# A change to a kernel

A Trainium2 kernel in raw Bass. Each change is traced through the code before it is run; then its result is given, and at the end why.

## The inputs

From the reference program:

~~~python
kernel_name = 'mk_decoder_postln_d2_seqx_r4_a55b09'
~~~

The reference program's inputs, by name, type and shape:

~~~text
x: float32 [4, 1024, 256]
ctx_1024: float32 [4, 77, 256]
L0_attn_rel_pos: float32 [1]
L0_attn_Wq: float32 [256, 256]
L0_attn_Wk: float32 [256, 256]
L0_attn_Wv: float32 [256, 256]
L0_attn_Wo: float32 [256, 256]
L0_xattn_W_out: float32 [256, 256]
L0_xattn_b_out: float32 [256]
L0_ffn_router_w: float32 [256, 64]
L0_ffn_router_b: float32 [64]
L0_ffn_w1: float32 [64, 256, 64]
L0_ffn_b1: float32 [64, 64]
L0_ffn_w2: float32 [64, 64, 256]
L0_ffn_b2: float32 [64, 256]
L0_ffn_sw1: float32 [2, 256, 512]
L0_ffn_sb1: float32 [2, 512]
L0_ffn_sw2: float32 [2, 512, 256]
L0_ffn_sb2: float32 [2, 256]
L1_attn_w_q: float32 [64, 256]
L1_attn_w_k: float32 [64, 256]
L1_attn_w_v: float32 [64, 256]
L1_attn_w_o: float32 [256, 64]
L1_attn_gate: float32 [1]
L1_attn_memory: float32 [64, 64]
L1_attn_memory_norm: float32 [64]
L1_xattn_W_q: float32 [256, 256]
L1_xattn_W_k: float32 [256, 256]
L1_xattn_W_v: float32 [256, 256]
L1_xattn_W_o: float32 [256, 256]
L1_xattn_b_o: float32 [256]
L1_ffn_router_w: float32 [8, 256]
L1_ffn_w_gate: float32 [8, 512, 256]
L1_ffn_w_up: float32 [8, 512, 256]
L1_ffn_w_down: float32 [8, 256, 512]
~~~

## The kernel

This version passes the check below. Parts that the changes do not touch are left out, as marked.

~~~python
from contextlib import ExitStack
import numpy as np
import concourse.bass as bass
from concourse import mybir
F32 = mybir.dt.float32
ALU = mybir.AluOpType
ACT = mybir.ActivationFunctionType
AX = mybir.AxisListType
P = 128
NB, SEQ, DM = 4, 1024, 256
NT = NB * SEQ
KC = DM // P
CTX = 77
XH, XD = 16, 16
VW = XD + 1
QH = 4 * CTX
RH, RD = 8, 32
MEM = 64
STEPS = SEQ // P
LN_EPS = 1e-5
CLIP = 1e-6
E0, H0, HS, ES = 64, 64, 512, 2
E1, H1, K1 = 8, 512, 2
K0 = 8
# ... lines 25 to 27 left out
CLEAR = 16
UNITS = ES * HS // P
TOTAL = STEPS * UNITS
# ... lines 31 to 33 left out
CAP = NT + P
ROW = DM + 4
class Banks:
    def __init__(self, jobs, rings, uses):
        self.place, turn = {}, {r: 0 for r in rings}
        for job, ring in jobs:
            k = rings[ring][turn[ring] % len(rings[ring])]
            turn[ring] += 1
            self.place[job] = (k, uses.get(k, 0))
            uses[k] = uses.get(k, 0) + 1
def take(nc, sems, name):
    sems.append(nc.alloc_semaphore(name))
    return sems[-1]
class Shared:
    def __init__(self, nc, sems):
        self.full = {k: take(nc, sems, f"full{k}") for k in ("w", 0, 1, 2, 3)}
        self.free = {k: take(nc, sems, f"free{k}") for k in ("w", 0, 1, 2, 3)}
        self.uses = {}
        self.dve_step, self.pool_step = Count(take(nc, sems, "dve_step")), Count(take(nc, sems, "pool_step"))
        self.turned, self.ready = take(nc, sems, "turned"), take(nc, sems, "ready")
class Count:
    def __init__(self, sem):
        self.sem, self.n = sem, 0
class SharedExperts:
    def __init__(self, nc, ctx, sems):
        def sb(name, shape):
            return ctx.enter_context(nc.sbuf_tensor(f"shared_{name}", shape, F32))
        self.wide = ctx.enter_context(nc.psum_tensor("wide", [P, 4, 512], F32))
        self.sw2, self.sw1 = sb("sw2", [P, UNITS, DM]), sb("sw1", [P, KC, ES * HS])
        self.sx, self.sh, self.sb1 = sb("sx", [P, 2, KC, NB * P]), sb("sh", [P, 2, NB * P]), sb("sb1", [P, UNITS])
        self.sw1_in, self.sw2_in, self.sb1_in = (take(nc, sems, f"shared_{n}_in") for n in ("sw1", "sw2", "sb1"))
        self.sx_in = [take(nc, sems, f"shared_sx_in{k}") for k in range(2)]
        self.full, self.done = take(nc, sems, "shared_full"), take(nc, sems, "shared_done")
        self.out_full = take(nc, sems, "shared_out_full")
    def load_rows(self, sp, src_t, s):
        for b in range(NB):
            at = b * SEQ + s * P
            sp.dma_start(self.sx[:, s % 2, :, b * P:(b + 1) * P],
                         src_t[:, at:at + P].rearrange("(c p) n -> p c n", p=P)).then_inc(self.sx_in[s % 2], 16)
    def inward(self, nc, pe, n, sp_h):
        s, u = n // UNITS, n % UNITS
        if n == 0:
            pe.wait_ge(self.sw1_in, 16 * ES)
        if u == 0:
            pe.wait_ge(self.sx_in[s % 2], 64 * (s // 2 + 1))
        if n:
            pe.wait_ge(self.done, n)
        for c in range(KC):
            ins = nc.tensor.matmul(sp_h, self.sw1[:, c, u * P:(u + 1) * P], self.sx[:, s % 2, c], start=c == 0,
                                   stop=c == KC - 1)
        ins.then_inc(self.full, 1)
    def activate(self, nc, act, n, sp_h):
        if n == 0:
            act.wait_ge(self.sb1_in, 16)
        act.wait_ge(self.full, n + 1)
        nc.scalar.activation(self.sh[:, n % 2], sp_h, ACT.Silu, bias=self.sb1[:, n % UNITS:n % UNITS + 1])\
            .then_inc(self.done, 1)
    def outward(self, nc, pe, n, sp_y):
        u = n % UNITS
        if n == 0:
            pe.wait_ge(self.sw2_in, 16)
        pe.wait_ge(self.done, n + 1)
        for b in range(NB):
            ins = nc.tensor.matmul(sp_y[b // 2][:, b % 2 * DM:(b % 2 + 1) * DM], self.sh[:, n % 2, b * P:(b + 1) * P],
                                   self.sw2[:, u], start=u == 0 and b % 2 == 0, stop=u == UNITS - 1,
                                   skip_group_check=True)
        if u == UNITS - 1:
            ins.then_inc(self.out_full, 1)
class Step:
    def __init__(self, eng, link):
        self.eng, self.link = eng, link
    def __call__(self, ins):
        self.link.n += 1
        ins.then_inc(self.link.sem, 1)
        self.eng.wait_ge(self.link.sem, self.link.n)
class Rest:
    def __init__(self, nc, ctx, link):
        self.nc, self.link, self.begun = nc, link, False
        self.ones = ctx.enter_context(nc.sbuf_tensor("rest_ones", [P, 2, NB], F32))
    def __call__(self, pool):
        step = Step(pool, self.link)
        if not self.begun:
            self.begun = True
            step(self.nc.gpsimd.memset(self.ones[:], 1.0))
        step(self.nc.gpsimd.tensor_tensor(self.ones[:, 1], self.ones[:, 0], self.ones[:, 0], ALU.pow))
WIDE = ("ret", "mx", "sc")
MARKS = ("ln1", "ln2", "res", "top", "put", "sig", "late", "unit")
def steady(sequence):
    order = []
    for n in range(STEPS + max(ahead for _, ahead, _ in sequence)):
        for stage, ahead, part in sequence:
            if 0 <= n - ahead < STEPS:
                order.append((stage, n - ahead, part))
    return order
def with_units(order):
    behind = {("wout", STEPS - 1, 1): 2, ("x2t", STEPS - 1, 1): 1, ("rt", STEPS - 1, 0): 2, ("rank", STEPS - 1, 0): 1,
              ("b2", STEPS - 1, 1): 2}
    out, unit = [], 0
    for job in order:
        out.append(job)
        for _ in range(behind.get(job, 0)):
            out.append(("unit", unit, 0))
            unit += 1
    assert unit == UNITS
    return out
def with_late(order):
    behind = [("x0t", 0, 1), ("sig", 0, 0), ("tri", 0, 1), ("num", 0, 1), ("ct", 0, 0), ("wo", 0, 1)]
    for i in range(4):
        behind += [("q", i, 1), ("mx", i, 1), ("mx", i, 3), ("num", i + 1, 1)]
    out = []
    for job in order:
        out.append(job)
        if job in behind:
            out.append(("late", STEPS * K0 + 1 - len(behind) + behind.index(job), 0))
    return out
def bank_jobs(order):
    return [(job, "wide" if job[0] in WIDE else "narrow") for job in order if job[0] not in MARKS]
SEQUENCE0 = [
    ("wo", 1, 0), ("wo", 1, 1), ("put", 3, 0), ("v", 0, 0), ("v", 0, 1), ("ln1", 1, 0),
    ("wout", 2, 0), ("wout", 2, 1), ("cwt", 3, 0), ("put", 3, 1), ("qk", 0, 0), ("x1t", 1, 0), ("x1t", 1, 1),
    ("mx", 1, 0), ("ln2", 2, 0), ("qk", 0, 1), ("b2", 3, 0), ("b2", 3, 1), ("mx", 1, 1), ("res", 1, 0), ("put", 3, 2),
    ("qk", 0, 2), ("x2t", 2, 0), ("x2t", 2, 1), ("mx", 1, 2), ("put", 3, 3), ("qk", 0, 3), ("mx", 1, 3), ("put", 3, 4),
    ("kt", 0, 0), ("ret", 0, 0), ("kt", 0, 1), ("put", 3, 5), ("mt", 1, 0), ("rt", 2, 0), ("put", 3, 6), ("put", 3, 7),
    ("sc", 1, 0), ("mix", 0, 0), ("top", 2, 0), ("ret", 0, 1), ("pv", 1, 0), ("sc", 1, 1), ("mix", 0, 1), ("up", 0, 0),
    ("rank", 2, 0), ("sc", 1, 2), ("pv", 1, 1), ("sc", 1, 3), ("pv", 1, 2), ("pv", 1, 3),
]
SEQUENCE1 = [
    ("x1t", 2, 0), ("x1t", 2, 1), ("wout", 3, 0), ("wout", 3, 1), ("q", 2, 0), ("rank", 4, 0), ("q", 2, 1),
    ("ln2", 3, 0), ("put", 4, 0), ("lqk", 1, 0), ("mx", 2, 0), ("lv", 1, 0), ("sig", 1, 0), ("x2t", 3, 0),
    ("mx", 2, 1), ("x2t", 3, 1), ("kvt", 1, 0), ("rt", 3, 0), ("mx", 2, 2), ("tri", 1, 0), ("tri", 1, 1),
    ("mx", 2, 3), ("num", 1, 0), ("num", 1, 1), ("top", 3, 0), ("mt", 2, 0), ("up", 1, 0),
    ("sc", 2, 0), ("ct", 1, 0), ("x0t", 0, 0), ("x0t", 0, 1),
    ("sc", 2, 1), ("wo", 1, 0), ("wo", 1, 1), ("pv", 2, 0),
    ("sc", 2, 2), ("ln1", 1, 0), ("pv", 2, 1), ("sc", 2, 3), ("pv", 2, 2), ("pv", 2, 3),
]
def attention_phase(nc, sems, shared, layer, d, src, src_t, dst, dst_t, experts, prefetch, lists, slots, weights, page_ends,
                    spare=None, route=None, block=None,
                    over=(), kept=(), late_on_pool=None, late_on_vector=None, units=None):
    first = layer == 0
    order = with_units(steady(SEQUENCE0)) if first else with_late(steady(SEQUENCE1))
# ... lines 174 to 176 left out
    E = experts
    R, K = (R0, K0) if first else (R1, K1)
    TS = NB * P
    with ExitStack() as ctx:
        def sb(name, shape, dt=F32):
            return ctx.enter_context(nc.sbuf_tensor(f"{name}_{layer}", shape, dt))
        def sem(name):
            return take(nc, sems, f"{name}_{layer}")
        wide = units.wide
        psum = {k: ctx.enter_context(nc.psum_tensor(f"bank{k}_{layer}", [P, 512], F32)) for k in range(4)}
# ... lines 187 to 225 left out
        before = sb("before", [P, P])
# ... lines 227 to 319 left out
        def filled(eng, job):
            k, use = plan.place[job]
            eng.wait_ge(full[k], use + 1)
            return psum[k]
        def emptied(eng, job):
            k, use = plan.place[job]
            eng.wait_ge(free[k], use + 1)
        def empties(ins, job):
            ins.then_inc(free[plan.place[job][0]], 1)
        def col(t):
            return t.rearrange("(c p) n -> p c n", p=P)
        def blanks(i):
            most = [(NB * P * K0 * (n + 1) // R0 + E - 1) // CLEAR + 1 for n in range(STEPS)]
            return range(most[i - 1] if i else 0, most[i])
        def clearing(n):
            if n < 3:
                return [(0, at) for at in blanks(0)[n * 2:(n + 1) * 2]]
            return [(n - 2, at) for at in blanks(n - 2)] if n - 2 < STEPS else []
# ... lines 338 to 356 left out
        READY = 31
        POOL_READY = 5 if first else 2
        def begin_here(eng):
            for of_before, count in over:
                eng.wait_ge(of_before, count)
        @block.sync
        def _(sp):
            def load(i):
                span = slice(i * P, (i + 1) * P)
                if kept:
                    of_rows, count = kept[i]
                    sp.wait_ge(of_rows, count)
                sp.dma_start(x[:, i % 2], src[:, span, :].rearrange("b s n -> s b n")).then_inc(x_in[i % 2], 16)
            def load_t(i):
                span = slice(i * P, (i + 1) * P)
                if first:
                    for b in range(NB):
                        sp.dma_start(xt[:, i % 2, :, b * P:(b + 1) * P],
                                     src_t[b, :, span].rearrange("(c p) n -> p c n", p=P)).then_inc(xt_in[i % 2], 16)
# ... lines 376 to 386 left out
            for n in range(STEPS + 3 if first else 0):
# ... lines 388 to 392 left out
                if 0 <= n - 3 < STEPS:
                    emptied(sp, ("b2", n - 3, 0))
                    emptied(sp, ("b2", n - 3, 1))
                    sp.dma_start(out_rows[(n - 3) * P:(n - 2) * P], x2s[:]).then_inc(sent_rows[0], 16)
                if 0 < n and n + 1 < STEPS:
                    filled(sp, ("x1t", n - 1, 0))
                    filled(sp, ("x1t", n - 1, 1))
# ... lines 400 to 412 left out
                if n == STEPS - 1:
                    filled(sp, ("v", n, 1))
                    filled(sp, ("qk", n, 3))
                    sp.dma_start(units.sw2[:], d["sw2"].rearrange("e (c p) n -> p (e c) n", p=P)).then_inc(units.sw2_in, 16)
                    filled(sp, ("up", n, 0))
                    for e in range(ES):
                        sp.dma_start(units.sw1[:, :, e * HS:(e + 1) * HS],
# ... lines 420 to 441 left out
                    sp.dma_start(out_rows[i * P:(i + 1) * P], x2[:, i % 2]).then_inc(sent_rows[i % 2], 16)
            for k, done in enumerate(sent_rows):
                sp.wait_ge(done, 16 * len(range(k, STEPS, len(sent_rows))))
            if first:
                sp.wait_ge(sent_cols, 64 * STEPS)
                sp.wait_ge(sent_place, 16 * STEPS)
                sp.wait_ge(sent_cw, 16 * STEPS)
        @block.gpsimd
        def _(pool):
            step = Step(pool, shared.pool_step)
            def norm_scale(which, i):
                var, mean = mv[:, which, :, 1], mv[:, which, :, 0]
                pool.wait_ge(mv_done[which], 2 * (i + 1))
                step(nc.gpsimd.tensor_tensor(rs[:, which, 0], var, eps[:], ALU.add))
                nc.gpsimd.tensor_tensor(rs[:, which, 2], mean, minus[:], ALU.mult)
                step(nc.gpsimd.tensor_tensor(rs[:, which, 1], rs[:, which, 0], half[:], ALU.pow))
                nc.gpsimd.tensor_tensor(rs[:, which, 3], rs[:, which, 2], rs[:, which, 1], ALU.mult)\
                    .then_inc(rstd[which], 1)
            begin_here(pool)
            nc.gpsimd.memset(half[:], -0.5)
            nc.gpsimd.memset(minus[:], -1.0)
            nc.gpsimd.memset(eps[:], LN_EPS).then_inc(pool_ready, 1)
            nc.gpsimd.memset(peak[:], 0.0).then_inc(pool_ready, 1)
            if first:
                nc.gpsimd.memset(zero[:], 0.0).then_inc(pool_ready, 1)
            pool.wait_ge(pool_ready, POOL_READY - (2 if first else 0))
            if not first:
                for n in range(LATE, LATE + 3):
                    late_on_pool(pool, n)
            pool.wait_ge(consts, 16 * len(loads))
            if first:
                for n in range(ES):
                    nc.gpsimd.tensor_tensor(b2[:], b2[:], sb2[0:E, n], ALU.add).then_inc(pool_ready, 1)
                    pool.wait_ge(pool_ready, POOL_READY - 1 + n)
            for stage, i, part_no in order:
                if stage == "late":
                    late_on_pool(pool, i)
                if stage == "ln1":
                    norm_scale(0, i)
                if stage == ("res" if first else "ln1"):
                    pool.wait_ge(x1_done, NB * (i + 1))
                    if i >= ahead:
                        emptied(pool, ("wout", i - ahead, 1))
                    nc.gpsimd.tensor_tensor(x1b[:, i % ahead], x[:, i % 2], bout[:].unsqueeze(1).broadcast_to([P, NB, DM]), ALU.add)\
                        .then_inc(x1b_done, 1)
                if stage == "ln2":
                    norm_scale(1, i)
                if stage == "put" and first and i < STEPS - 1:
                    if part_no == 0:
                        pool.wait_ge(slot_done, i + 1)
# ... lines 492 to 495 left out
                    for k in range(at, at + 4):
                        pool.indirect_dma_start(
                            out=lists, out_offset=bass.IndirectOffsetOnAxis(ap=slots[:, b, i, k:k + 1], axis=0),
                            in_=z2[i % 3][:, b, :], in_offset=None).then_inc(scattered[i % 3], 16)
                if stage == "put" and not first:
                    pool.wait_ge(slot_done, i + 1)
                    for b in range(NB):
# ... lines 503 to 511 left out
        def _(act):
            def move(out, in_, job):
                empties(nc.scalar.activation(out, in_, ACT.Copy), job)
            begin_here(act)
            if not first:
                act.wait_ge(consts, 16 * len(loads))
                nc.scalar.activation(small[:, 0:1], gate[:], ACT.Exp, scale=-1.0).then_inc(gate_exp, 1)
            for job in order:
# ... lines 520 to 529 left out
                if stage in ("x0t", "x1t", "x2t"):
                    out = {"x0t": xt, "x1t": x1t, "x2t": x2t}[stage]
                    ps = filled(act, job)
                    if stage == "x2t" and first and i:
                        act.wait_ge(sent_cols, 64 * i)
                    move(out[:, :, p * 2 * P:(p + 1) * 2 * P].rearrange("p c (b n) -> p b c n", b=2),
# ... lines 536 to 569 left out
                if stage == "ln2":
                    act.wait_ge(rstd[1], i + 1)
                    if not first and i >= 2:
                        act.wait_ge(scattered[i % 2], 16 * NB * K1 * (i // 2))
                        act.wait_ge(sent_rows[i % 2], 16 * (i // 2))
# ... lines 575 to 579 left out
        def _(dve):
            step = Step(dve, shared.dve_step)
            made = [0]
            def make(ins):
                made[0] += 1
                ins.then_inc(ready, 1)
                dve.wait_ge(ready, made[0])
            def norm_sums(which, job, z, residual):
                stage, i, p = job
                if first or stage == "wout":
                    of = slice(2 * p, 2 * p + 2)
                    numbers = (2 * p, 2 * p + 1)
                else:
                    of = slice(p, NB, 2)
                    numbers = (p, p + 2)
                ps = filled(dve, job)
                empties(nc.vector.tensor_tensor(z[:, of], ps[:].rearrange("p (b n) -> p b n", b=2), residual[:, of],
                                                ALU.add), job)
                emptied(dve, job)
                nc.vector.bn_stats(stats[:, which, numbers[0]], z[:, numbers[0]])
                step(nc.vector.bn_stats(stats[:, which, numbers[1]], z[:, numbers[1]]))
                nc.vector.bn_aggr(mv[:, which, numbers[0]], stats[:, which, numbers[0]])
                nc.vector.bn_aggr(mv[:, which, numbers[1]], stats[:, which, numbers[1]]).then_inc(mv_done[which], 1)
            begin_here(dve)
            if first:
                nc.vector.memset(state[:], 0.0).then_inc(state_done, 1)
                make(nc.vector.memset(total[:], 0.0))
            else:
                make(nc.vector.memset(state[:], 0.0))
                make(nc.vector.memset(v[:], 1.0))
            make(nc.vector.memset(vals[:], 0.0))
            make(nc.vector.memset(ones[:], 0.0))
            if not first:
                for n in range(LATE, LATE + 3):
                    late_on_vector(dve, n)
            dve.wait_ge(consts, 16 * len(loads))
            make(nc.vector.tensor_reduce(mask2[:], head_mask[:].rearrange("p (m h) -> p h m", h=2), AX.X, ALU.add))
            make(nc.vector.tensor_reduce(sel_at[:], ident[:].rearrange("p (r n) -> p n r", r=4)[:, 0:4], AX.X, ALU.add))
            make(nc.vector.tensor_copy(sel[:], sel_at[:].unsqueeze(2).broadcast_to([P, 4, CTX])))
            make(nc.vector.memset(ones_row[:], 1.0))
            make(nc.vector.memset(base[:], 0.0))
            make(nc.vector.memset(counts[:], 0.0))
            if first:
                make(nc.vector.reciprocal(scale_qk[:, 2:4], scale_qk[:, 0:2]))
                make(nc.vector.tensor_scalar(scale_qk[:, 2:4], scale_qk[:, 2:4], float(RD) ** -0.5, None, ALU.mult))
                for g in range(2):
                    make(nc.vector.tensor_scalar(state_mask[:, g].rearrange("p r n -> p (r n)"), block_mask[:],
                                                 decay_s[:, g:g + 1], None, ALU.mult))
            else:
                dve.wait_ge(gate_exp, 1)
                make(nc.vector.tensor_scalar(small[:, 1:2], small[:, 0:1], 1.0, None, ALU.add))
                make(nc.vector.reciprocal(small[:, 2:3], small[:, 1:2]))
                make(nc.vector.tensor_scalar(mixw[:, 0:1], small[:, 2:3], -1.0, 1.0, ALU.mult, ALU.add))
# ... lines 633 to 659 left out
            for job in order:
                stage, i, p = job
                if stage == "late":
                    late_on_vector(dve, i)
                if stage == "qk":
                    ps = filled(dve, job)
# ... lines 666 to 668 left out
                if stage == "ret":
                    ps = filled(dve, job)
                    empties(nc.vector.tensor_tensor(
                        prob[:, p].rearrange("p (m n) -> p m n", n=P), ps[:].rearrange("p r (m n) -> p (r m) n", n=P),
                        causal[:].unsqueeze(1).broadcast_to([P, 16, P]), ALU.mult), job)
                if stage == "up" and first:
                    ps = filled(dve, job)
                    added = ps[:, 0:NB * 2 * RD].rearrange("p (b g n) -> p b g n", b=NB, g=2)
# ... lines 677 to 693 left out
                if stage == "tri":
                    ps = filled(dve, job)
                    empties(nc.vector.tensor_tensor(tri[:, p], ps[:, 0:2 * P].rearrange("p (b n) -> p b n", b=2),
                                                    causal[:].unsqueeze(1).broadcast_to([P, 2, P]), ALU.mult), job)
                if stage == "num":
                    ps = filled(dve, job)
                    two = ps[:, 0:4 * (MEM + 1)].rearrange("p (b a n) -> p b a n", b=2, a=2)
# ... lines 701 to 710 left out
                    nc.vector.tensor_tensor(comb[:, p:NB:2], part[:, p, 0], part[:, p, 1], ALU.add)\
                        .then_inc(comb_done, 1)
                if stage == "up" and not first:
                    ps = filled(dve, job)
                    if i:
                        emptied(dve, ("up", i - 1, 0))
                    empties(nc.vector.tensor_tensor(state[:, :, 0:MEM + 1], state[:, :, 0:MEM + 1],
                                                    ps[:, 0:2 * (MEM + 1)].rearrange("p (b n) -> p b n", b=2),
# ... lines 719 to 722 left out
                if stage == "wout":
# ... lines 724 to 731 left out
                    norm_sums(1, job, z2[i % ago], x1b[:, i % ahead])
                if stage == "mx":
                    ps = filled(dve, job)
                    if i == 0:
# ... lines 736 to 759 left out
                if stage == "top":
# ... lines 761 to 765 left out
                    step(nc.vector.reciprocal(tsum[:, 1], tsum[:, 0]))
                if stage == "top" and first:
                    for b in range(NB):
                        ins = nc.vector.match_replace(rest[:, b], top8[:, b], ex[:, b], -1.0)
# ... lines 770 to 780 left out
                    ins.then_inc(mask_done, 1)
                if stage == "top" and not first:
                    for b in range(NB):
                        ins = nc.vector.max_index(top_u[:, b], top8[:, b], ex[:, b])
# ... lines 785 to 847 left out
        def _(pe):
            mm, tr = nc.tensor.matmul, nc.tensor.transpose
            def take_bank(job):
                k, use = plan.place[job]
                if use:
                    pe.wait_ge(free[k], use)
                return psum[k]
            def fills(ins, job):
                ins.then_inc(full[plan.place[job][0]], 1)
            def quarter(r):
                return slice(32 * r, 32 * (r + 1))
            def toks(b):
                return slice(b * P, (b + 1) * P)
# ... lines 861 to 875 left out
            for job in order:
# ... lines 877 to 938 left out
                if stage == "up" and first:
# ... lines 940 to 949 left out
                    fills(ins, job)
                if stage == "wo" and first:
                    emptied(pe, ("mix", i, p))
                    for bb in range(2):
# ... lines 954 to 986 left out
                if stage == "tri":
                    pe.wait_ge(sig_done, i + 1)
                    for b in range(2):
                        for h in range(2):
# ... lines 991 to 993 left out
                            if b:
                                fills(ins, (stage, i, h))
                if stage == "num":
                    if i:
                        emptied(pe, ("up", i - 1, 0))
                    emptied(pe, ("kvt", i, 0))
                    for h in range(2):
                        emptied(pe, ("tri", i, h))
                    wide_n = 2 * (MEM + 1)
                    for b in range(2):
# ... lines 1004 to 1007 left out
                        for h in range(2):
                            ins = mm(outs[h][:, b * wide_n:b * wide_n + MEM + 1], tri[:, h, b], v[:, 2 * b + h],
                                     start=False, stop=True, skip_group_check=True)
                            if b:
                                fills(ins, (stage, i, h))
                if stage == "up" and not first:
                    for b in range(2):
                        for h in range(2):
# ... lines 1016 to 1018 left out
                if stage == "ct":
# ... lines 1020 to 1023 left out
                    fills(ins, job)
                if stage == "wo" and not first:
                    emptied(pe, ("ct", i, 0))
                    for b in range(2):
# ... lines 1028 to 1033 left out
                if stage == "q":
# ... lines 1035 to 1038 left out
                    fills(ins, job)
                if stage == "mx":
                    if first:
                        emptied(pe, ("x1t", i, p // 2))
# ... lines 1043 to 1050 left out
                if stage == "mt":
                    emptied(pe, ("mx", i, NB - 1))
                    for b in range(NB):
                        ins = tr(out[:, toks(b)], peak[:, b], ident[:])
# ... lines 1055 to 1103 left out
                    pe.wait_ge(cw_done, i + 1)
                    for b in range(NB):
                        ins = tr(out[0:E, toks(b)], cw[:, b], ident[:])
                    fills(ins, job)
                if stage == "b2":
                    emptied(pe, ("cwt", i, 0))
                    for bb in range(2):
                        ins = mm(out[:, bb * DM:(bb + 1) * DM], cwt[:, toks(2 * p + bb)], b2[:], start=True, stop=True)
                    fills(ins, job)
        if first:
            put_of = [(scattered[k], 16 * NB * K0 * len(range(k, STEPS - 1, 3))) for k in range(3)]
            over = [(sent_rows[0], 16 * STEPS), (sent_cols, 64 * STEPS), (sent_place, 16 * STEPS),
                    (sent_cw, 16 * STEPS), (slot_done, STEPS), put_of[2]]
            over += [(blank[k], 16 * len(blanks(k))) for k in range(STEPS)]
            return over, put_of[:2], (slot_done, STEPS)
        return ([(sent_rows[k], 16 * len(range(k, STEPS, 2))) for k in range(2)] + [(slot_done, STEPS)],
                [(scattered[k], 16 * NB * K1 * len(range(k, STEPS, 2))) for k in range(2)])
PAGES_OF_STEP = [(NB * P * K0 * (s + 1)) // R0 + E0 - 1 for s in range(STEPS)]
LATE = STEPS * K0 - 24
AHEAD = 3
FIRST_UNITS = 20
PLAN_BEHIND = UNITS + 4
def feed_order():
    begun = -(-PAGES_OF_STEP[0] // 4)
    order, unit, eighth, weigh, to_send = [], [UNITS], [0], [0], []
    def units(n):
        for _ in range(n):
            if unit[0] <= TOTAL:
                order.append(("unit", unit[0]))
                if to_send:
                    order.append(("send", to_send.pop()))
                if unit[0] and unit[0] % UNITS == 0:
                    order.append(("base", unit[0] // UNITS - 1))
                    to_send.append(unit[0] // UNITS - 1)
                unit[0] += 1
    def sums(n):
        for _ in range(n):
            if eighth[0] < STEPS * K0:
                order.append(("sum", eighth[0]))
                if eighth[0] >= K0 and eighth[0] % K0 == 4:
                    order.append(("norm", eighth[0] // K0 - 1))
                eighth[0] += 1
    def weights(n):
        for _ in range(n):
            if weigh[0] < 6 * STEPS:
                order.append(("weigh", weigh[0]))
                weigh[0] += 1
    units(FIRST_UNITS)
    for j in range(QUADS0):
        order.append(("quad", j))
        if to_send:
            order.append(("send", to_send.pop()))
        if j < begun:
            if j:
                weights(1)
            units(0 if j % 3 == 0 else 1)
        else:
            weights(1)
            units(1 if j % 2 else 0)
        if j >= begun + 2:
            sums(1)
    while unit[0] <= TOTAL:
        units(1)
        sums(1)
    if to_send:
        order.append(("send", to_send.pop()))
    sums(STEPS * K0)
    return [job for job in order if job[0] not in ("sum", "norm") or job < (job[0], (LATE - 5) // K0 if job[0] == "norm" else LATE)]
def feed_phase(nc, sems, shared_sems, d, w1, w_in, lists, page_ends, results, slots, weights, last_x2, last_slots, src, src_t, dst,
               spare, route, block, over, put_before, placed,
               sums_memory, experts):
    I32 = mybir.dt.int32
    QUADS, NX, NW1, NW2, NY, NG, NA = QUADS0, 3, 2, 3, 2, 4, 2
    order = feed_order()
    with ExitStack() as ctx:
        def sb(name, shape, dt=F32):
            return ctx.enter_context(nc.sbuf_tensor(f"e_{name}", shape, dt))
        def sem(name):
            return take(nc, sems, f"e_{name}")
        def bank(name):
            return ctx.enter_context(nc.psum_tensor(f"e_{name}", [P, 512], F32))
        sp_h, sp_y, hp = experts.wide[:, 0], [experts.wide[:, 1], experts.wide[:, 2]], experts.wide[:, 3]
        xp = ctx.enter_context(nc.psum_tensor("e_xp", [P, 2, 512], F32))
        yp = ctx.enter_context(nc.psum_tensor("e_yp", [P, 2, 512], F32))
# ... lines 1188 to 1225 left out
        summed = sem("summed")
        weighed = sem("weighed")
        routed_in = sem("routed_in")
        stats_done, mv_done, ve_done, rstd = sem("stats_done"), sem("mv_done"), sem("ve_done"), sem("rstd")
# ... lines 1230 to 1236 left out
        PLANNED = 8
        by_step = src.rearrange("(b s) n -> s b n", b=NB)
        out_by_step = dst.rearrange("(b s) n -> s b n", b=NB)
        def begin_here(eng):
            for of_before, count in over:
                eng.wait_ge(of_before, count)
        def rows_of(dram, j):
            return dram[4 * j * R0:4 * (j + 1) * R0, :].rearrange("(h a p) n -> p h a n", h=2, a=2)
        def scale(pool, s):
            pool.wait_ge(mv_done, s + 1)
            nc.gpsimd.tensor_tensor(mv[:, s % 2, :, 2], mv[:, s % 2, :, 1], eps[:], ALU.add).then_inc(ve_done, 1)
            pool.wait_ge(ve_done, s + 1)
            nc.gpsimd.tensor_tensor(mv[:, s % 2, :, 3], mv[:, s % 2, :, 2], half[:], ALU.pow).then_inc(rstd, 1)
        def store(pool, s):
            pool.wait_ge(out_done, s + 1)
            pool.dma_start(out_by_step[s * P:(s + 1) * P], acc[s % NA]).then_inc(stored[s % NA], 16)
        def load_base(pool, s):
            pool.wait_ge(base_sent, 16 * (s + 1))
            if s >= NA:
                pool.wait_ge(stored[s % NA], 16 * (s // NA))
            pool.dma_start(acc[s % NA], out_by_step[s * P:(s + 1) * P]).then_inc(acc_in[s % NA], 16)
        def gather(pool, c):
# ... lines 1259 to 1262 left out
            if k == 1:
                load_base(pool, s)
            if s >= 1 and k == 4:
                scale(pool, s - 1)
            if s >= 1 and k == 7:
                store(pool, s - 1)
            if c:
# ... lines 1270 to 1277 left out
        def add_up(dve, n):
# ... lines 1279 to 1284 left out
            if k == 0:
                dve.wait_ge(weighed, 6 * (s + 1))
            for b in range(NB):
                ins = nc.vector.scalar_tensor_tensor(out=acc[s % NA][:, b], in0=picked[:, n % NG, b],
# ... lines 1289 to 1304 left out
        def norm(dve, n):
            dve.wait_ge(rstd, n + 1)
            for b in range(NB):
                ins = nc.vector.tensor_scalar(acc[n % NA][:, b], acc[n % NA][:, b], mv[:, n % 2, b, 0:1],
                                              mv[:, n % 2, b, 3:4], ALU.subtract, ALU.mult)
            ins.then_inc(out_done, 1)
        def late_on_pool(pool, n):
            if n + AHEAD < STEPS * K0:
                gather(pool, n + AHEAD)
            elif n == STEPS * K0 - 1:
                scale(pool, STEPS - 1)
            elif n == STEPS * K0:
                store(pool, STEPS - 1)
        def late_on_vector(dve, n):
            if n < STEPS * K0:
                add_up(dve, n)
            else:
                norm(dve, STEPS - 1)
            if n < STEPS * K0 and n % K0 == 4:
                norm(dve, n // K0 - 1)
        @block.sync
        def _(sp):
            def load_quad(j):
                if j >= NX:
                    sp.wait_ge(x_full, j - NX + 1)
                sp.dma_start(x[:, j % NX], rows_of(lists, j)).then_inc(x_in[j % NX], 16)
            def store_quad(j):
                sp.wait_ge(y_done, j + 1)
                sp.dma_start(rows_of(results, j), y[:, j % NY]).then_inc(sent[j % NY], 16)
            def load_rows(s):
                if s:
                    sp.wait_ge(base_sent, 16 * s)
                sp.dma_start(base, by_step[s * P:(s + 1) * P]).then_inc(base_in, 16)
            def send_base(s):
                sp.wait_ge(sy_used, s + 1)
                sp.dma_start(out_by_step[s * P:(s + 1) * P], base).then_inc(base_sent, 16)
            def load_w2(h):
                sp.dma_start(w2[h * H0:(h + 1) * H0, :, 0:DM], d["w2"].rearrange("(e p) n -> p e n", p=H0))\
                    .then_inc(w2_in, 16)
            begin_here(sp)
            for a, b in loads2:
                sp.dma_start(a, b).then_inc(consts2, 16)
            load_rows(0)
            def load_route(s):
                sp.dma_start(routed[:], route[s].rearrange("a p n -> p a n")).then_inc(routed_in, 16)
            load_route(0)
            shared = 2
            for kind, n in order:
                if kind == "quad":
                    if n == 0:
                        for of_before, count in put_before:
                            sp.wait_ge(of_before, count)
                        sp.wait_ge(put, 16 * NB * K0)
                        for j in range(NX):
                            load_quad(j)
                    if n + NX < QUADS:
                        load_quad(n + NX)
                    if n:
                        store_quad(n - 1)
                if kind == "weigh" and n % 6 == 0 and n:
                    sp.wait_ge(weighed, n - 1)
                    load_route(n // 6)
                if kind == "unit" and n and n % UNITS == 0 and shared < STEPS:
                    sp.wait_ge(experts.full, n)
                    experts.load_rows(sp, src_t, shared)
                    shared += 1
                    if n == UNITS:
                        load_w2(0)
                        load_w2(1)
                if kind == "send":
                    send_base(n)
                    if n + 1 < STEPS:
                        load_rows(n + 1)
            store_quad(QUADS - 1)
            for n in range(NY):
                sp.wait_ge(sent[n], 16 * len(range(n, QUADS, NY)))
            sp.wait_ge(base_sent, 16 * STEPS)
        @block.gpsimd
        def _(pool):
            of_last, count = placed
# ... lines 1385 to 1396 left out
            for of_before, count in put_before:
                pool.wait_ge(of_before, count)
            for c in range(LATE + AHEAD):
                gather(pool, c)
        @block.scalar
        def _(act):
            def move(out, in_):
                return nc.scalar.activation(out, in_, ACT.Copy)
            def turn_out(j):
                act.wait_ge(x_full, j + 1)
                move(xt[:, j % 2].rearrange("p h a c n -> p h (a c n)"), xp[:]).then_inc(xt_done, 1)
            def rows_out(j):
                if j >= NY:
                    act.wait_ge(sent[j % NY], 16 * (j // NY))
                act.wait_ge(y_full, j + 1)
                move(y[:, j % NY].rearrange("p h a n -> p h (a n)"), yp[:]).then_inc(y_done, 1)
            for kind, n in order:
                if kind == "unit" and n < TOTAL:
                    experts.activate(nc, act, n, sp_h[:])
                if kind == "quad":
                    if n == 0:
                        begin_here(act)
# ... lines 1419 to 1431 left out
        def _(dve):
            step = [0]
            def work(ins):
                step[0] += 1
                ins.then_inc(plan, 1)
                dve.wait_ge(plan, step[0])
# ... lines 1438 to 1465 left out
            def begin():
                dve.wait_ge(turned, 1)
                work(nc.vector.tensor_copy(plan_i[:], hp[0:1, :].rearrange("p (g n) -> p n g", g=4)[:, 0:QUADS]))
                assert step[0] == PLANNED, step
                dve.wait_ge(w2_in, 32)
                nc.vector.tensor_copy(w2[:].rearrange("p (g q) n -> p q g n", q=2)[:, :, :, DM], b1[:]).then_inc(plan, 1)
                dve.wait_ge(plan, PLANNED + 1)
                dve.wait_ge(w_in, 16)
                stage(0)
            for kind, n in order:
                if kind == "quad":
                    if n == 0:
                        begin()
                    if n + 1 < QUADS:
                        stage(n + 1)
                if kind == "weigh":
                    s, part = n // 6, n % 3
                    pair = slice(n % 6 // 3 * 2, n % 6 // 3 * 2 + 2)
                    place, cw = (routed[:, a].rearrange("p (b e) -> p b e", b=NB)[:, pair] for a in range(2))
                    if n:
                        dve.wait_ge(weighed, n)
                    else:
                        dve.wait_ge(put, 16 * NB * K0)
# ... lines 1489 to 1496 left out
                    else:
                        ins = nc.vector.tensor_reduce(weights[:, pair, s, :], same, AX.X, ALU.add)
                    ins.then_inc(weighed, 1)
                if kind == "base":
                    dve.wait_ge(base_in, 16 * (n + 1))
                    dve.wait_ge(experts.out_full, n + 1)
# ... lines 1503 to 1506 left out
                    ins.then_inc(sy_used, 1)
                if kind == "sum":
                    add_up(dve, n)
                if kind == "norm":
                    norm(dve, n)
        @block.tensor
        def _(pe):
            mm, tr = nc.tensor.matmul, nc.tensor.transpose
            def rows_in(j):
                pe.wait_ge(x_in[j % NX], 16 * (j // NX + 1))
                if j:
                    pe.wait_ge(xt_done, j)
                for h in range(2):
                    for a in range(2):
                        for c in range(KC):
                            ins = tr(xp[:, h, (a * KC + c) * P:(a * KC + c + 1) * P],
                                     x[:, j % NX, h, a, c * P:(c + 1) * P], ident[:])
                ins.then_inc(x_full, 1)
            def inward(j):
                pe.wait_ge(staged, 8 * j + 4)
                pe.wait_ge(xt_done, j + 1)
                if j:
                    pe.wait_ge(h_done, 2 * j)
                for a in range(2):
                    for c in range(KC):
                        for h in range(2):
                            ins = mm(hp[h * H0:(h + 1) * H0, a * R0:(a + 1) * R0], w1s[:, j % NW1, h, a, c],
                                     xt[:, j % 2, h, a, c], start=c == 0, stop=c == KC - 1)
                ins.then_inc(h_full, 1)
            def outward(j):
                pe.wait_ge(h_done, 2 * (j + 1))
                if j:
                    pe.wait_ge(y_done, j)
                for a in range(2):
                    for h in range(2):
                        lanes = slice(h * H0, (h + 1) * H0)
                        ins = mm(yp[:, h, a * DM:(a + 1) * DM], ht[lanes, j % 2, a], w2s[lanes, j % NW2, a, 0:DM],
                                 start=True, stop=True)
                ins.then_inc(y_full, 1)
# ... lines 1546 to 1576 left out
    def put(T, item):
        at.setdefault(min(T, PAGES1), []).append(item)
# ... lines 1579 to 1597 left out
def gated_phase(nc, sems, shared, d, wg, wu, w_in, lists, page_ends, results, slots, weights, src, dst, block, over,
                put_before, wide):
    HC = H1 // P
    I32 = mybir.dt.int32
    NX, NY, NG, NA, NW = 3, 3, 4, 3, 3
    UNITS1 = STEPS * NB
    order = gated_order()
    with ExitStack() as ctx:
        def sb(name, shape, dt=F32):
            return ctx.enter_context(nc.sbuf_tensor(f"d_{name}", shape, dt))
        def sem(name):
            return take(nc, sems, f"d_{name}")
        def bank(name):
            return ctx.enter_context(nc.psum_tensor(f"d_{name}", [P, 512], F32))
        gp, up = [wide[:, k] for k in range(2)], [wide[:, 2 + k] for k in range(2)]
# ... lines 1613 to 1647 left out
        PLANNED = 6
        by_step = src.rearrange("(b s) n -> s b n", b=NB)
        def begin_here(eng):
            for of_before, count in over:
                eng.wait_ge(of_before, count)
        def page(dram, T):
            return dram[T * R1:(T + 1) * R1, :]
        @block.sync
        def _(sp):
            def load(T):
                if T >= NX:
                    sp.wait_ge(x_full, T - NX + 1)
                sp.dma_start(x[:, T % NX], page(lists, T)).then_inc(x_in[T % NX], 16)
            def load_base(s):
                if s >= NA:
                    sp.wait_ge(stored[s % NA], 16 * NB * (s // NA))
                sp.dma_start(acc[:, s % NA], by_step[s * P:(s + 1) * P]).then_inc(acc_in[s % NA], 16)
            def store(T):
                sp.wait_ge(y_done, T + 1)
                sp.dma_start(page(results, T), y[:, T % NY]).then_inc(sent[T % NY], 16)
# ... lines 1668 to 1702 left out
            def gather(u):
                s, b = u // NB, u % NB
                if b == 0:
                    for k in range(NY):
                        pool.wait_ge(sent[k], 16 * len(range(k, PAGES1_OF_STEP[s], NY)))
                if u >= NG:
                    pool.wait_ge(summed, u - NG + 1)
                for k in range(K1):
                    pool.indirect_dma_start(
                        out=picked[:, u % NG, k, :], out_offset=None, in_=results[0:PAGES1_OF_STEP[s] * R1, :],
                        in_offset=bass.IndirectOffsetOnAxis(ap=slots[:, b, s, k:k + 1], axis=0)).then_inc(got[u % NG], 16)
            def scale(u):
                pool.wait_ge(mv_done, u + 1)
                nc.gpsimd.tensor_tensor(mv[:, u % 4, 2:3], mv[:, u % 4, 1:2], eps[:], ALU.add).then_inc(ve_done, 1)
                pool.wait_ge(ve_done, u + 1)
                nc.gpsimd.tensor_tensor(mv[:, u % 4, 3:4], mv[:, u % 4, 2:3], half[:], ALU.pow).then_inc(rstd, 1)
# ... lines 1719 to 1727 left out
            def turn_out(T):
                act.wait_ge(x_full, T + 1)
                nc.scalar.activation(xt[:, T % 2], xp[:, 0:DM].rearrange("p (c n) -> p c n", c=KC), ACT.Copy)\
                    .then_inc(xt_done, 1)
# ... lines 1732 to 1741 left out
        def _(dve):
            step = [0]
            links = Step(dve, shared.dve_step)
            def work(ins):
                step[0] += 1
                ins.then_inc(plan, 1)
                dve.wait_ge(plan, step[0])
# ... lines 1749 to 1759 left out
            def stage(T):
                e = dve.value_load(expert_i[0:1, T:T + 1], min_val=0, max_val=E1 - 1)
                if T >= NW:
                    dve.wait_ge(u_full, T - NW + 1)
                for n, w in enumerate((wg, wu)):
                    nc.vector.tensor_copy(ws[:, T % NW, n], w[:, :, bass.ds(e * H1, H1)]).then_inc(staged, 1)
            def rows_out(T):
                dve.wait_ge(y_full, T + 1)
                if T >= NY:
                    dve.wait_ge(sent[T % NY], 16 * (T // NY))
                nc.vector.tensor_copy(y[:, T % NY], yp[T % 2][:, 0:DM]).then_inc(y_done, 1)
            dve.wait_ge(w_in, 48)
            stage(0)
            for kind, n in order:
                if kind == "tile":
# ... lines 1775 to 1779 left out
                    dve.wait_ge(g_done, n + 1)
                    nc.vector.tensor_tensor(h[:, n % 2], gate[:, n % 2], up[n % 2][:], ALU.mult).then_inc(h_done, 1)
                    if n:
                        rows_out(n - 1)
# ... lines 1784 to 1810 left out
            def rows_in(T):
                pe.wait_ge(x_in[T % NX], 16 * (T // NX + 1))
                if T:
                    pe.wait_ge(xt_done, T)
                for c in range(KC):
                    ins = tr(xp[:, c * P:(c + 1) * P], x[:, T % NX, c * P:(c + 1) * P], ident[:])
                ins.then_inc(x_full, 1)
            def expert(T):
                return pe.value_load(expert_i[0:1, T:T + 1], min_val=0, max_val=E1 - 1)
# ... lines 1820 to 1832 left out
            def outward(T):
                e = expert(T)
                pe.wait_ge(h_done, T + 1)
                if T >= 2:
                    pe.wait_ge(y_done, T - 1)
                for c in range(HC):
                    ins = mm(yp[T % 2][:, 0:DM], h[:, T % 2, c * P:(c + 1) * P],
                             wd_flat[:, bass.ds(e * (HC * DM) + c * DM, DM)], start=c == 0, stop=c == HC - 1)
                ins.then_inc(y_full, 1)
# ... lines 1842 to 1854 left out
def decoder(nc, a, out):
    def scratch(name, shape):
        return nc.dram_tensor(name, shape, F32, kind="Internal").ap()
# ... lines 1858 to 1872 left out
    with ExitStack() as ctx:
        big = ctx.enter_context(nc.sbuf_tensor("big", [P, 4 * 4096], F32))
        sems = []
        w_in = ctx.enter_context(nc.semaphore("w_in"))
        page_ends0 = ctx.enter_context(nc.sbuf_tensor("page_ends0", [P, STEPS, E0], F32))
        slots0 = ctx.enter_context(nc.sbuf_tensor("slots0", [P, NB, STEPS, K0], mybir.dt.uint32))
        weights0 = ctx.enter_context(nc.sbuf_tensor("weights0", [P, NB, STEPS, K0], F32))
        page_ends1 = ctx.enter_context(nc.sbuf_tensor("page_ends1", [P, STEPS, E1], F32))
        slots1 = ctx.enter_context(nc.sbuf_tensor("slots1", [P, NB, STEPS, K1], mybir.dt.uint32))
        weights1 = ctx.enter_context(nc.sbuf_tensor("weights1", [P, NB, STEPS, K1], F32))
        halves = [big[:, n * 8192:(n + 1) * 8192] for n in range(2)]
        as_cols = [t.rearrange("p (c n) -> p c n", c=KC) for t in halves]
        def load_layer0(sp, n):
            sp.dma_start(as_cols[0], a["L0_w1"].rearrange("(c p) n -> p c n", p=P)).then_inc(w_in, 16)
        def load_layer1(sp, n):
            sp.dma_start(as_cols[n], a[("L1_wg", "L1_wu")[n]].rearrange("(c p) n -> p c n", p=P)).then_inc(w_in, 16)
        sums_memory = [ctx.enter_context(nc.sbuf_tensor(f"sums_{name}", shape, F32)) for name, shape in (
# ... lines 1890 to 1933 left out
def kernel(**inputs):
# ... lines 1935 to 1961 left out
    for name, array in laid.items():
        arrays[f"in_{name}"] = np.ascontiguousarray(array)
        aps[name] = nc.dram_tensor(f"in_{name}", array.shape, F32, kind="ExternalInput").ap()
    out = nc.dram_tensor("out", (NT, DM), F32, kind="ExternalOutput").ap()
# ... lines 1966 to 1969 left out
~~~

## The check

Each version is built for the chip and then run in the instruction-level simulator with its race detector on. The run must end, and the outputs must be finite and agree with the reference within bounds. A version can fail by a data race, a semaphore race, a deadlock, NaN or inf, wrong values, a read of memory that it has not written, or a refusal by the build. The simulator fills memory that was never written with NaN and refuses most reads of bytes that still belong to an earlier tile. The race detector takes semaphore waits and drains, with what follows from them, as order. Queue order serves between TensorE's matmuls and transposes, except in the row-tile case below; on another engine it does not order a compute instruction's write after an earlier compute instruction's read, whatever the distance. It also counts as data races, when nothing orders them, two engines on one PSUM bank and 32-partition quadrant, reads included; two matmuls from different row tiles of one tiling mode into one bank and quadrant; and two Pool instructions in which different Q7 cores both read or both write the same 16 partitions, the cores being counted from each operand's start partition. A wait on an engine's compute instruction covers its earlier compute instructions. Most reads of SBUF or PSUM bytes last written under another tensor's name are refused, padding included.

## Change 1, to the kernel above

~~~diff
--- before.py
+++ after.py
@@ -139,7 +139,7 @@
 def with_late(order):
     behind = [("x0t", 0, 1), ("sig", 0, 0), ("tri", 0, 1), ("num", 0, 1), ("ct", 0, 0), ("wo", 0, 1)]
     for i in range(4):
-        behind += [("q", i, 1), ("mx", i, 1), ("mx", i, 3), ("num", i + 1, 1)]
+        behind += [("q", i, 1), ("mx", i, 1), ("mx", i, 3), ("num", i + 1, 1)] + [("up", i + 1, 0)][:int(i < 3)]
     out = []
     for job in order:
         out.append(job)
@@ -457,6 +457,9 @@
                 step(nc.gpsimd.tensor_tensor(rs[:, which, 1], rs[:, which, 0], half[:], ALU.pow))
                 nc.gpsimd.tensor_tensor(rs[:, which, 3], rs[:, which, 2], rs[:, which, 1], ALU.mult)\
                     .then_inc(rstd[which], 1)
+            if not first:
+                for n in range(LATE, LATE + 3):
+                    late_on_pool(pool, n)
             begin_here(pool)
             nc.gpsimd.memset(half[:], -0.5)
             nc.gpsimd.memset(minus[:], -1.0)
@@ -465,9 +468,6 @@
             if first:
                 nc.gpsimd.memset(zero[:], 0.0).then_inc(pool_ready, 1)
             pool.wait_ge(pool_ready, POOL_READY - (2 if first else 0))
-            if not first:
-                for n in range(LATE, LATE + 3):
-                    late_on_pool(pool, n)
             pool.wait_ge(consts, 16 * len(loads))
             if first:
                 for n in range(ES):
@@ -600,6 +600,9 @@
                 step(nc.vector.bn_stats(stats[:, which, numbers[1]], z[:, numbers[1]]))
                 nc.vector.bn_aggr(mv[:, which, numbers[0]], stats[:, which, numbers[0]])
                 nc.vector.bn_aggr(mv[:, which, numbers[1]], stats[:, which, numbers[1]]).then_inc(mv_done[which], 1)
+            if not first:
+                for n in range(LATE, LATE + 3):
+                    late_on_vector(dve, n)
             begin_here(dve)
             if first:
                 nc.vector.memset(state[:], 0.0).then_inc(state_done, 1)
@@ -609,9 +612,6 @@
                 make(nc.vector.memset(v[:], 1.0))
             make(nc.vector.memset(vals[:], 0.0))
             make(nc.vector.memset(ones[:], 0.0))
-            if not first:
-                for n in range(LATE, LATE + 3):
-                    late_on_vector(dve, n)
             dve.wait_ge(consts, 16 * len(loads))
             make(nc.vector.tensor_reduce(mask2[:], head_mask[:].rearrange("p (m h) -> p h m", h=2), AX.X, ALU.add))
             make(nc.vector.tensor_reduce(sel_at[:], ident[:].rearrange("p (r n) -> p n r", r=4)[:, 0:4], AX.X, ALU.add))
@@ -1119,7 +1119,7 @@
         return ([(sent_rows[k], 16 * len(range(k, STEPS, 2))) for k in range(2)] + [(slot_done, STEPS)],
                 [(scattered[k], 16 * NB * K1 * len(range(k, STEPS, 2))) for k in range(2)])
 PAGES_OF_STEP = [(NB * P * K0 * (s + 1)) // R0 + E0 - 1 for s in range(STEPS)]
-LATE = STEPS * K0 - 24
+LATE = STEPS * K0 - 28
 AHEAD = 3
 FIRST_UNITS = 20
 PLAN_BEHIND = UNITS + 4
@@ -1160,7 +1160,7 @@
         else:
             weights(1)
             units(1 if j % 2 else 0)
-        if j >= begun + 2:
+        if j >= begun + 2 and (j - begun) % 3:
             sums(1)
     while unit[0] <= TOTAL:
         units(1)
@@ -1361,9 +1361,9 @@
                         load_quad(n + NX)
                     if n:
                         store_quad(n - 1)
-                if kind == "weigh" and n % 6 == 0 and n:
-                    sp.wait_ge(weighed, n - 1)
-                    load_route(n // 6)
+                if kind == "weigh" and n % 6 == 5 and n + 1 < 6 * STEPS:
+                    sp.wait_ge(weighed, n)
+                    load_route((n + 1) // 6)
                 if kind == "unit" and n and n % UNITS == 0 and shared < STEPS:
                     sp.wait_ge(experts.full, n)
                     experts.load_rows(sp, src_t, shared)
~~~

### Trace

1. The diff, hunk by hunk.
 - `with_late`: up to one `("up", i + 1, 0)` anchor per `i`, gated by `int(i < 3)`; touches the "late" jobs of layer 1.
 - Pool: `late_on_pool` for `range(LATE, LATE + 3)` moves ahead of `begin_here(pool)` and the memsets.
 - Vector: the matching `late_on_vector` loop moves ahead of `begin_here(dve)`.
 - `LATE`: `STEPS * K0 - 24` becomes `- 28`.
 - `feed_order`: `sums(1)` is skipped on every third quad.
 - SP: `load_route` moves from weigh `n % 6 == 0` to `n % 6 == 5`; touches `routed`, `weighed`, `routed_in`.

2. Numbering before the change. STEPS * K0 = 64 and LATE = 40. The prologue issues 40, 41, 42. `behind` has 6 + 4*4 = 22 entries, and the job number is `STEPS * K0 + 1 - len(behind) + behind.index(job)`, so the first is 43 and the last is 64. Contiguous.

3. Numbering after. LATE = 36, so the prologue issues 36, 37, 38. `[("up", i + 1, 0)][:int(i < 3)]` yields one entry for i = 0, 1, 2 and none for i = 3: 3 more. `len(behind)` = 25, so the first late number is 65 - 25 = 40 and the last is 64. Does anything issue 39? The feed side ends lower: its filter keeps `job < ("sum", LATE)`, meaning sums 0 to 35. The feed's Pool loop `for c in range(LATE + AHEAD)` gathers 0 to 38. Nothing printed issues late 39.

4. What late 39 would have done. On Pool, `gather(pool, n + AHEAD)` is gather 42. On Vector, `add_up(dve, 39)`, with s = 4 and k = 7, the last summand of step 4. Both are absent. Late 36 still brings gather 39, 37 brings 40, 38 brings 41, and late 40 brings gather 43.

5. Consequence through the printed waits. Late 41 on Pool is gather 44: s = 5, k = 4, so `scale(pool, s - 1)` runs scale(4), whose first line is `pool.wait_ge(mv_done, s + 1)`, that is 5. The instructions that raise `mv_done` lie in left-out lines of `add_up`; one completion per step fits `s + 1`, and statistics of the finished sum can come only after k = 7. Step 4's k = 7 call is the missing 39, so `mv_done` stands at 4 after steps 0 to 3.

6. Could step 5 supply the fifth increment? That needs add_up(47). On Vector, late 44 runs add_up(44), then, as 44 % 8 == 4, `norm(dve, 4)`, which begins `dve.wait_ge(rstd, n + 1)`, that is 5. `rstd` is raised by scale(4), blocked on `mv_done`. Vector cannot pass norm(4) to reach add_up(47), so Pool and Vector block each other.

7. The other missing half. Gather 42 would fill `picked` slot 42 % 4 = 2. The wait of add_up(42) is left out; if it counts DMA completions per slot, Vector stops there earlier, since gather 46, the next of slot 2, is queued behind scale(4) on Pool. The outcome has the same form, so it does not decide the verdict.

8. Feed norms. The filter's norm bound is (36 - 5) // 8 = 3, keeping norms 0, 1, 2. Norm 3 is then due with sum 36, and late 36 on Vector does run `norm(dve, 3)`. Gather 39 contains store(3), waiting for `out_done` 4 from that norm. This split is consistent.

9. Prologue ahead of `begin_here`. Is there a cycle? Gather 41 has k = 1 and runs load_base(5), whose `base_sent` >= 96 comes from the feed's SP queue, which needs neither prologue. Pool's store(3) needs Vector's norm(3), which needs `rstd` 4 from scale(3) in gather 36, already in the feed. No cycle shows; the memory behind `acc` and `picked` is partly left out.

10. Quads. Skipping some `sums(1)` delays sums; the trailing `sums(STEPS * K0)` still emits them all in order. Weigh jobs precede no later than before, so the `weighed` wait of k = 0 is not made worse.

11. `load_route`. Formerly weigh 6 waited for `weighed` 5 and loaded route 1; now weigh 5 waits for `weighed` 5 and loads (5 + 1) // 6 = 1. The wait's value is equal, only earlier on the queue. At n = 47, n + 1 = 48 is not below 48, so no route 8. Whether weigh 5 reads `routed` is partly left out, though its visible branch reduces `same`; the protection is unchanged in value.

12. Weighing. The route hunk and the moved prologues show no fault. The gap at 39 is arithmetic and holds on every schedule: four jobs left the feed while three anchors were added. The unseen increment of `mv_done` is the only inferred link. The forecast is that layer 1 stalls around steps 4 and 5 of the delayed sums, Pool in scale(4) and Vector no later than norm(4), and the run cannot end.

Verdict before the run: it deadlocks (chance of passing: 4 in 100).

### Result

The version deadlocked.

~~~text
DeadlockException: Deadlock detected!
simulate(): machine quiescent with 17 timeline(s) still parked — deadlock:
  core 0 I-20901: parked on SemWait { wait: SyncWait { sync_type: semaphore, id: 105, ant_name: Some("full3"), wait_mode: sem_ge_imm, wait_value: Some(63), wait_reg: None }, receive_overhead_ns: 0 }
  core 0 I-21018: parked on SemWait { wait: SyncWait { sync_type: semaphore, id: 183, ant_name: Some("e_summed"), wait_mode: sem_ge_imm, wait_value: Some(40), wait_reg: None }, receive_overhead_ns: 8 }
  core 0 I-21722: parked on SemWait { wait: SyncWait { sync_type: semaphore, id: 102, ant_name: Some("full0"), wait_mode: sem_ge_imm, wait_value: Some(61), wait_reg: None }, receive_overhead_ns: 8 }
[cut]
~~~

## Trying a fix

Steps 3 and 4 found it: late 39 is missing. The cut message fits: `e_summed` waits for 40, while sums 0 to 38 supply 39. That wait's line is left out; `full0` and `full3` are likely downstream. A 26th anchor supplies late 39 and keeps `LATE` at 36.

~~~diff
--- before.py
+++ after.py
@@ -140,5 +140,5 @@
     behind = [("x0t", 0, 1), ("sig", 0, 0), ("tri", 0, 1), ("num", 0, 1), ("ct", 0, 0), ("wo", 0, 1)]
     for i in range(4):
-        behind += [("q", i, 1), ("mx", i, 1), ("mx", i, 3), ("num", i + 1, 1)] + [("up", i + 1, 0)][:int(i < 3)]
+        behind += [("q", i, 1), ("mx", i, 1), ("mx", i, 3), ("num", i + 1, 1), ("up", i + 1, 0)]
     out = []
     for job in order:
~~~

`behind` has 6 + 4 * 5 = 26 entries, so late jobs run 39 to 64, directly after 36, 37 and 38. Each `up` follows its `num` in SEQUENCE1, keeping the order. Late 64 lands at `up` 4, before `x0t` 5, so the last store still precedes the turn of step 7. The remaining risk is a race or wait hidden in left-out lines by the moved prologues or route load; it looks modest. Chance of passing: 87 in 100.

The patched version passed the check.

The pass confirms that one more anchor closes the gap; it was not run on a chip. The patch cures the fault: late 39 is now issued, no wait is added, and `LATE` stays at 36. Only the cap `int(i < 3)` is given up. The count of 39 for `e_summed` assumed one increment per sum, in left-out lines. No hunk was tested alone, so those for prologues, quads and `load_route` are not separately proven.

## Why change 1 failed

The deciding rule comes from the code: the late numbers must begin at `LATE + 3`, where the prologues stop. Before the change 22 anchors and `LATE` = 40 met it, with 65 - 22 = 43. The change took four sums from the feed and added three anchors. A chip would be harmed too: by the code, a wait whose increment is never issued hangs there as well.

The trace in hindsight. The forecast was right, and steps 3 and 4 decided it.

The place of the stall was likely wrong. Step 6 says "late 44 runs add_up(44)", and step 12 has "Pool in scale(4)". With one increment per sum, a standing wait for the fortieth means that sum 40 had not completed, so Vector never reached sum 44. If Pool's left-out wait is the one for gather 43, it also stops before scale(4), which belongs to gather 44; that is likely, not shown.

Steps 5 to 7 rested on left-out lines of `add_up` and `gather`. By the same count Vector did not reach sum 42 either, so the earlier stop that step 7 considers, at add_up(42), was likely not the one met. The message does not say which engine held the printed wait. The patched version keeps the route and prologue hunks, which supports steps 9 and 11.

To carry over. When a change moves the boundary of a job range split between two issuers, list the first and last number each issues and check that none is skipped, above all where one side numbers backwards from the end by a list's length.
